# Warm-up matmuls, prologue row spreads, the tail of the x-scale reduction and the first hidden rows of the gated cross-attention and FFN kernel

A Trainium2 kernel in raw Bass, reviewed for correctness before it was run.

## The reference

~~~python
import numpy as np
import jax
import jax.numpy as jnp
def _softmax(x, axis=-1):
    return jax.nn.softmax(x, axis=axis)
def _gelu(x):
    return jax.nn.gelu(x, approximate=True)
def _silu(x):
    return jax.nn.silu(x)
def _sigmoid(x):
    return jax.nn.sigmoid(x)
def _layernorm(x, axis=-1, eps=1e-05):
    m = jnp.mean(x, axis=axis, keepdims=True)
    v = jnp.var(x, axis=axis, keepdims=True)
    return (x - m) / jnp.sqrt(v + eps)
def _scatter_add(tgt, idx, src, axis=0):
    return tgt.at[idx].add(src)
def _segment_sum(src, seg, n):
    return jax.ops.segment_sum(src, seg, n)
kernel_name = 'mk_flamingo_gated_d1_seqx_r2_5f55a1'
def setup_inputs(seed: int=0):
    np.random.seed(seed)
    _w = jnp.asarray
    def _rec_inputs():
        import jax
        import jax.numpy as jnp
        _rk = jax.random.key(seed)
        x = -0.000125 + 0.9999 * jax.random.normal(jax.random.fold_in(_rk, 1), (8, 512, 512), jnp.float32)
        _lenS = 512 - jax.random.randint(jax.random.fold_in(_rk, 7), (8,), 0, max(1, 512 // 4) + 1, jnp.int32)
        _lenS2 = 512 - jax.random.randint(jax.random.fold_in(_rk, 8), (8,), 0, max(1, 512 // 4) + 1, jnp.int32)
        _ctx_1024P = jax.random.normal(jax.random.fold_in(_rk, 11), (8, 16, 512), jnp.float32)
        _ctx_1024c = jax.random.dirichlet(jax.random.fold_in(_rk, 511), 0.3 * jnp.ones((16,), jnp.float32), (8, 512))
        _ctx_1024t = jnp.einsum('bsk,bkd->bsd', _ctx_1024c, _ctx_1024P)
        _ctx_1024t = _ctx_1024t * jax.lax.rsqrt(jnp.mean(jnp.square(_ctx_1024t)) + 1e-12) * 0.953939
        ctx_1024 = -1.52775e-05 + 0.999936 * (_ctx_1024t + 0.3 * jax.random.normal(jax.random.fold_in(_rk, 611), (8, 512, 512), jnp.float32))
        _g = jax.random.normal(jax.random.fold_in(_rk, 9001), (2, 1), jnp.float32)
        _g = jnp.sign(_g) * jnp.maximum(jnp.abs(_g), 1.0) + (_g == 0) * 1.0
        g_xattn = _g[0]
        g_ffn = _g[1]
        return (x, ctx_1024, g_xattn, g_ffn)
    x, ctx_1024, g_xattn, g_ffn = _rec_inputs()
    def _L0_xattn_setup():
        import jax, jax.numpy as jnp
        import numpy as np
        N_HEADS = 4
        IN_FEATURES = 512
        def _channel_attention(qm, km, vm, scale):
            b, n, c = qm.shape
            d = c // N_HEADS
            qh = qm.reshape(b, n, N_HEADS, d).transpose(0, 2, 3, 1)
            kh = km.reshape(b, n, N_HEADS, d).transpose(0, 2, 3, 1)
            vh = vm.reshape(b, n, N_HEADS, d).transpose(0, 2, 3, 1)
            scores = jnp.einsum('bhdn,bhen->bhde', qh, kh) * scale
            attn = jax.nn.softmax(scores, axis=-1)
            out = jnp.einsum('bhde,bhen->bhdn', attn, vh)
            return out.transpose(0, 3, 1, 2).reshape(b, n, c)
        key = jax.random.key(seed)
        ks = jax.random.split(key, 20)
        B, HW, C = (2, 8192, 512)
        inp = {'q': jax.random.normal(ks[0], (B, HW, C), dtype=jnp.float32), 'k': jax.random.normal(ks[1], (B, HW, C), dtype=jnp.float32), 'v': jax.random.normal(ks[2], (B, HW, C), dtype=jnp.float32)}
        names = ['wqg', 'bqg', 'wkg', 'bkg', 'wvg', 'bvg', 'wql', 'bql', 'wkl', 'bkl', 'wvl', 'bvl', 'wp', 'bp']
        for i, n in enumerate(names):
            inp[n] = jax.random.normal(ks[3 + i], (C,), dtype=jnp.float32)
        return inp
    _L0_xattn_all = _L0_xattn_setup()
    _L0_xattn_in = {k: v for k, v in _L0_xattn_all.items() if k in ('wqg', 'bqg', 'wkg', 'bkg', 'wvg', 'bvg', 'wql', 'bql', 'wkl', 'bkl', 'wvl', 'bvl', 'wp', 'bp')}
    del _L0_xattn_all
    def _L0_ffn_setup():
        import jax, jax.numpy as jnp
        import numpy as np
        QP = 127.0
        MIN_RANGE = 1e-06
        def _ste_round(x):
            return x + jax.lax.stop_gradient(jnp.round(x) - x)
        def _quant_per_tensor(x):
            scale = jnp.maximum(jnp.max(jnp.abs(x)), MIN_RANGE) / QP
            return (_ste_round(x / scale), scale)
        def _qlinear(x2d, w, b):
            xq, sx = _quant_per_tensor(x2d)
            wq, sw = _quant_per_tensor(w)
            out = jnp.matmul(xq, wq.T) + b[None, :]
            return out * (sw * sx)
        key = jax.random.key(seed)
        k = jax.random.split(key, 5)
        B, N, D, H = (8, 512, 512, 2048)
        return {'x': jax.random.normal(k[0], (B, N, D), dtype=jnp.float32), 'w1': jax.random.normal(k[1], (H, D), dtype=jnp.float32) * 0.02, 'b1': jax.random.normal(k[2], (H,), dtype=jnp.float32) * 0.02, 'w2': jax.random.normal(k[3], (D, H), dtype=jnp.float32) * 0.02, 'b2': jax.random.normal(k[4], (D,), dtype=jnp.float32) * 0.02}
    _L0_ffn_all = _L0_ffn_setup()
    _L0_ffn_in = {k: v for k, v in _L0_ffn_all.items() if k in ('w1', 'b1', 'w2', 'b2')}
    del _L0_ffn_all
    return {'x': x, 'ctx_1024': ctx_1024, 'g_xattn': g_xattn, 'g_ffn': g_ffn, 'L0_xattn_wqg': _L0_xattn_in['wqg'], 'L0_xattn_bqg': _L0_xattn_in['bqg'], 'L0_xattn_wkg': _L0_xattn_in['wkg'], 'L0_xattn_bkg': _L0_xattn_in['bkg'], 'L0_xattn_wvg': _L0_xattn_in['wvg'], 'L0_xattn_bvg': _L0_xattn_in['bvg'], 'L0_xattn_wql': _L0_xattn_in['wql'], 'L0_xattn_bql': _L0_xattn_in['bql'], 'L0_xattn_wkl': _L0_xattn_in['wkl'], 'L0_xattn_bkl': _L0_xattn_in['bkl'], 'L0_xattn_wvl': _L0_xattn_in['wvl'], 'L0_xattn_bvl': _L0_xattn_in['bvl'], 'L0_xattn_wp': _L0_xattn_in['wp'], 'L0_xattn_bp': _L0_xattn_in['bp'], 'L0_ffn_w1': _L0_ffn_in['w1'], 'L0_ffn_b1': _L0_ffn_in['b1'], 'L0_ffn_w2': _L0_ffn_in['w2'], 'L0_ffn_b2': _L0_ffn_in['b2']}
def reference(x, ctx_1024, g_xattn, g_ffn, L0_xattn_wqg, L0_xattn_bqg, L0_xattn_wkg, L0_xattn_bkg, L0_xattn_wvg, L0_xattn_bvg, L0_xattn_wql, L0_xattn_bql, L0_xattn_wkl, L0_xattn_bkl, L0_xattn_wvl, L0_xattn_bvl, L0_xattn_wp, L0_xattn_bp, L0_ffn_w1, L0_ffn_b1, L0_ffn_w2, L0_ffn_b2):
    import jax
    import jax.numpy as jnp
    def _L0_xattn_ref(q, k, v, wqg, bqg, wkg, bkg, wvg, bvg, wql, bql, wkl, bkl, wvl, bvl, wp, bp):
        import jax, jax.numpy as jnp
        import numpy as np
        N_HEADS = 4
        IN_FEATURES = 512
        def _channel_attention(qm, km, vm, scale):
            b, n, c = qm.shape
            d = c // N_HEADS
            qh = qm.reshape(b, n, N_HEADS, d).transpose(0, 2, 3, 1)
            kh = km.reshape(b, n, N_HEADS, d).transpose(0, 2, 3, 1)
            vh = vm.reshape(b, n, N_HEADS, d).transpose(0, 2, 3, 1)
            scores = jnp.einsum('bhdn,bhen->bhde', qh, kh) * scale
            attn = jax.nn.softmax(scores, axis=-1)
            out = jnp.einsum('bhde,bhen->bhdn', attn, vh)
            return out.transpose(0, 3, 1, 2).reshape(b, n, c)
        scale = IN_FEATURES ** (-0.5)
        att_global = _channel_attention(q * wqg + bqg, k * wkg + bkg, v * wvg + bvg, scale)
        att_local = _channel_attention(q * wql + bql, k * wkl + bkl, v * wvl + bvl, scale)
        att = att_global + att_local
        return 2.0 * att * wp + bp
    def _L0_ffn_ref(x, w1, b1, w2, b2):
        import jax, jax.numpy as jnp
        import numpy as np
        QP = 127.0
        MIN_RANGE = 1e-06
        def _ste_round(x):
            return x + jax.lax.stop_gradient(jnp.round(x) - x)
        def _quant_per_tensor(x):
            scale = jnp.maximum(jnp.max(jnp.abs(x)), MIN_RANGE) / QP
            return (_ste_round(x / scale), scale)
        def _qlinear(x2d, w, b):
            xq, sx = _quant_per_tensor(x2d)
            wq, sw = _quant_per_tensor(w)
            out = jnp.matmul(xq, wq.T) + b[None, :]
            return out * (sw * sx)
        B, N, D = x.shape
        h = _qlinear(x.reshape(-1, D), w1, b1)
        h = jax.nn.gelu(h, approximate=False)
        o = _qlinear(h, w2, b2)
        return o.reshape(B, N, -1)
    x = x + jnp.tanh(g_xattn[0]) * _L0_xattn_ref(_layernorm(x, axis=-1), ctx_1024, ctx_1024, L0_xattn_wqg, L0_xattn_bqg, L0_xattn_wkg, L0_xattn_bkg, L0_xattn_wvg, L0_xattn_bvg, L0_xattn_wql, L0_xattn_bql, L0_xattn_wkl, L0_xattn_bkl, L0_xattn_wvl, L0_xattn_bvl, L0_xattn_wp, L0_xattn_bp)
    x = x + jnp.tanh(g_ffn[0]) * _L0_ffn_ref(_layernorm(x, axis=-1), L0_ffn_w1, L0_ffn_b1, L0_ffn_w2, L0_ffn_b2)
    return x
_drawn_inputs = setup_inputs
def setup_inputs(seed=0):
    import zlib
    import numpy as np
    out = dict(_drawn_inputs(seed))
    spreads = {}
    factors = {}
    for name, (base, spread) in spreads.items():
        noise = np.random.default_rng([zlib.crc32(name.encode()), seed]).standard_normal(out[name].shape)
        drawn = base * np.exp(spread * noise) if base else spread * noise
        out[name] = jnp.asarray(drawn.astype(out[name].dtype))
    for name, factor in factors.items():
        out[name] = (out[name] * factor).astype(out[name].dtype)
    return out
~~~

## The kernel before

This version passed the check below.

Parts that the change does not touch are left out, as marked.

~~~python
from contextlib import ExitStack
import concourse.bass as bass
from concourse import mybir
P = 128
F32 = mybir.dt.float32
BF16 = mybir.dt.bfloat16
F16 = mybir.dt.float16
I16 = mybir.dt.int16
ALU = mybir.AluOpType
ACT = mybir.ActivationFunctionType
AX = mybir.AxisListType
EPS = 1e-5
QP = 127.0
MIN_RANGE = 1e-6
MAGIC = 12582912.0
def gated_xattn_ffn(nc, x, ctx, ctxT, gates, cols, turned, b2, rows, blocks, w1T, w2T, out):
    B, N, D = x.shape
    HID = w1T.shape[1]
    NH = D // P
    NT = N // P
    KH = HID // P
    T = B * NT
    SCALE = float(D) ** -0.5
    PIECES = 8
    PW = NH * HID // PIECES
    SLOTS = 3
    CH = 4
    CW = KH // CH * N
    SPILLED = B - SLOTS
    MAXIMA = B * CH - 2 + 2 * KH // CH
    PAIR = 2 * P + 1
    PLAIN = 1
    HK = KH // 2
    HN = N // 2
# ... lines 35 to 40 left out
    spill = nc.dram_tensor("spilled_hidden", (SPILLED * CH, P, CW), F32, kind="Internal").ap()
    with ExitStack() as es:
        def sb(name, shape, dt):
            return es.enter_context(nc.sbuf_tensor(name, shape, dt))
        def sem(name):
            return es.enter_context(nc.semaphore(name))
        X = sb("X", [P, B, NT, D], F32)
# ... lines 48 to 83 left out
        RUNS = NT * NH // 2 - 1
# ... lines 85 to 115 left out
        WQ, BQ, WV, BV = \
            [[colv[:, (4 * g + c) * NH:(4 * g + c + 1) * NH] for g in range(2)] for c in range(4)]
        WP = colv[:, 8 * NH:9 * NH]
        B1 = colv[:, 9 * NH:9 * NH + KH]
        PS = es.enter_context(nc.psum_tensor("PS", [P, 8, 512], F32))
# ... lines 121 to 127 left out
        OUT_BANK = [0, 1, 6, 7]
        def spread(bank):
            return PS[:, bank, 0:P]
        H_BANK = [0, 1, 2, 3, 6, 7]
        def hidden_bank(s, h):
            return H_BANK[(KH * s + h) % len(H_BANK)]
        assert KH * SLOTS % len(H_BANK) == 0
        psX = PS[:, 4:6, :].bitcast(BF16).rearrange("p a (k n) -> p (a k) n", n=N)
        cols_in, gates_in, rows_in, blocks_in, b2_in = (sem(n) for n in
            ("cols_in", "gates_in", "rows_in", "blocks_in", "b2_in"))
        spread_done, scaled = sem("spread_done"), sem("scaled")
        x_in = [sem(f"x_in{b}") for b in range(B)]
        k_in = [sem(f"k_in{s}") for s in range(2)]
        cT_in = [sem(f"cT_in{s}") for s in range(2)]
        first_in = sem("first_in")
        w1_in = [sem(f"w1_in{k}") for k in range(NH)]
        w2_in = [sem(f"w2_in{n}") for n in range(2)]
        zeroed = sem("zeroed")
        ident_ready = sem("ident_ready")
        ones_ready = sem("ones_ready")
        consts = sem("consts")
        tanh_ready = sem("tanh_ready")
        setup = sem("setup")
        bn_done, aggr_done, ln_step, nmr_done = (sem(n) for n in ("bn_done", "aggr_done", "ln_step", "nmr_done"))
        q_done, ks_step, g_done, sk_done, rh_done = (sem(n) for n in
            ("q_done", "ks_step", "g_done", "sk_done", "rh_done"))
        yf_done, x0_done = sem("yf_done"), sem("x0_done")
        w1a_step = sem("w1a_step")
        kc_done, ya_done, w1v_done = sem("kc_done"), sem("ya_done"), sem("w1v_done")
        a_done, aT_done, L_done, r_done = (sem(n) for n in ("a_done", "aT_done", "L_done", "r_done"))
        gw_done, s_done, exp_done = (sem(n) for n in ("gw_done", "s_done", "exp_done"))
        rz_done, rw_done, en_done, t_done, tn_done, tl_done = (sem(n) for n in
# ... lines 160 to 224 left out
        LAST_BANK = (3, 4, 6)
# ... lines 226 to 236 left out
        TURN = {product: n + 1 for n, product in enumerate(m for p in range(PLAIN, B) for m in order(p))}
# ... lines 238 to 332 left out
        def _(pool):
# ... lines 334 to 338 left out
            nc.gpsimd.memset(first_row, 0.0).then_inc(zeroed, 1)
            nc.gpsimd.memset(ones, 1.0).then_inc(ones_ready, 1)
            for s in range(2):
                nc.gpsimd.memset(k_sb[s][:, :, :, P:P + 1], 1.0).then_inc(consts, 1)
            pool.wait_ge(zeroed, 3)
            nc.gpsimd.affine_select(out=ident[:, :], in_=ident[:, :], compare_op=ALU.not_equal, fill=1.0, base=0,
                                    pattern=[[-1, P]], channel_multiplier=1).then_inc(ident_ready, 1)
            for g in range(2):
                nc.gpsimd.memset(sel[:, 32 * g + NH:32 * g + 2 * NH], 1.0).then_inc(consts, 1)
# ... lines 348 to 350 left out
            def rstd_x(b):
                pool.wait_ge(aggr_done, 4 * b + 4)
                wait(pool, q_done, 4 * b)
                nc.gpsimd.tensor_scalar(ve1[:, :], mv[:, :, 1], EPS, 1.0, ALU.add, ALU.mult).then_inc(ln_step, 1)
                nc.gpsimd.tensor_scalar(nmean1[:, :], mv[:, :, 0], -1.0, 1.0, ALU.mult, ALU.mult).then_inc(ln_step, 1)
                pool.wait_ge(ln_step, 3 * b + 2)
                nc.gpsimd.tensor_tensor(rstd1[:, :], ve1[:, :], half[:, 0:NT], ALU.pow).then_inc(ln_step, 1)
                pool.wait_ge(ln_step, 3 * b + 3)
                nc.gpsimd.tensor_tensor(nmr1[:, :], nmean1[:, :], rstd1[:, :], ALU.mult).then_inc(nmr_done, 1)
            def key_sum(b):
                pool.wait_ge(k_in[b % 2], key_loads(b))
                wait(pool, sk_done, b)
                total = ksum.rearrange("p (a h) e -> p a h e", a=2)
                nc.gpsimd.tensor_tensor(total, key_tile(b, 0), key_tile(b, 1), ALU.add).then_inc(ks_step, 1)
                for i in range(2, NT):
                    pool.wait_ge(ks_step, 3 * b + i - 1)
                    nc.gpsimd.tensor_tensor(total, total, key_tile(b, i), ALU.add).then_inc(ks_step, 1)
            def key_rows(b):
                pool.wait_ge(kc_done, b - 1)
                nc.gpsimd.tensor_tensor(Rh[0:64, :], Rh[0:64, :], rowc[0:64, :], ALU.mult).then_inc(rh_done, 1)
            def weighted(b):
                pool.wait_ge(rz_done, b + 1)
                nc.gpsimd.tensor_tensor(rw[:, :], rZ[:, :], wp2[:, :], ALU.mult).then_inc(rw_done, 1)
                pool.wait_ge(rw_done, b + 1)
                for j in range(2 * NH):
                    nc.gpsimd.tensor_scalar(E_sb[:, j, :], E_sb[:, j, :], rw[:, j:j + 1], 1.0,
                                            ALU.mult, ALU.mult).then_inc(en_done, 1)
            def rstd_out(b):
                if b < B - 1:
                    pool.wait_ge(sq_done, 4 * b + 4)
                    nc.gpsimd.tensor_scalar(ve2[:, 4 * b:4 * b + 4], ssq[:, 4 * b:4 * b + 4], 1.0 / D, EPS,
                                            ALU.mult, ALU.add).then_inc(ve_done, 1)
                if b < B - 1:
                    pool.wait_ge(ve_done, b + 1)
                else:
                    pool.wait_ge(last_ve, 1)
                nc.gpsimd.tensor_tensor(rstd[:, 4 * b:4 * b + 4], ve2[:, 4 * b:4 * b + 4], half[:, 0:4],
                                        ALU.pow).then_inc(rstd_done, 1)
            def quantise_w1(q):
                pool.wait_ge(w1_step, 4 * NH + 4)
                w = w_stage[:, q * PW:q * PW + PW]
                nc.gpsimd.tensor_scalar(w, w, ISW1, MAGIC, ALU.mult, ALU.add).then_inc(w1y_done, 1)
                pool.wait_ge(w1y_done, q + 1)
                nc.gpsimd.tensor_scalar(w1q[:, q * PW:q * PW + PW], w, -MAGIC, 1.0, ALU.add, ALU.mult).then_inc(w1q_done, 1)
            pool.wait_ge(consts, 9)
            for b in range(-2, B + 1):
                if b + 2 < B:
                    rstd_x(b + 2)
                if b == B - 2:
                    pool.wait_ge(g_done, B - 1)
                    pool.wait_ge(ks_step, 3 * (B - 1))
                    pool.wait_ge(nm_done, NT)
                    pool.wait_ge(rstd_done, 1)
                    for i in range(NT):
                        nc.gpsimd.tensor_scalar(y_first[:, i].rearrange("p k d -> p (k d)"), X[:, 0, i, :],
                                                nmean[:, i:i + 1], rstd[:, i:i + 1], ALU.add, ALU.mult).then_inc(yf_done, 1)
                if 1 <= b < B - 1:
                    key_rows(b + 1)
                if b + 2 < B:
                    key_sum(b + 2)
                if 1 <= b < B:
                    rstd_out(b - 1)
                if b == B - 2:
                    quantise_w1(0)
                    quantise_w1(1)
                    pool.wait_ge(en_done, 8 * B)
                    for q in range(2, 5):
                        quantise_w1(q)
                if b == B - 1:
                    for q in range(5, PIECES - 1):
                        quantise_w1(q)
                if b == B:
                    rstd_out(b - 1)
                if 0 <= b < B - 2:
                    weighted(b + 1)
            pool.wait_ge(xs_step, 4)
            nc.gpsimd.tensor_tensor(XROOT, XALL, half[:, 0:1], ALU.pow).then_inc(xs_pow, 1)
            pool.wait_ge(w2_step, 8)
            pool.wait_ge(mxd_done, B)
            for n, q in enumerate(range(CH)):
                w = w_stage[:, q * CW:(q + 1) * CW]
# ... lines 432 to 435 left out
            pool.wait_ge(w2q_done, CH)
            pool.wait_ge(h_done, KH * (B - 2))
            nc.gpsimd.tensor_tensor(T3, B22, B12, ALU.subtract).then_inc(weight_sums, 1)
            pool.wait_ge(weight_sums, 1)
            pool.wait_ge(h_done, KH * (B - 1))
            nc.gpsimd.tensor_tensor(T2, T3, B11, ALU.add).then_inc(weight_sums, 1)
        @block.scalar
        def _(act):
            act.dma_start(row_vectors, rows).then_inc(rows_in, 16)
            act.dma_start(colv[:, :], cols).then_inc(cols_in, 16)
            act.dma_start(tg[:, :], gates.to_broadcast([P, 2])).then_inc(gates_in, 16)
# ... lines 447 to 450 left out
            def squares(b, tiles):
                out = q_sb[0].rearrange("p i h d -> p i (h d)") if b == B - 1 else sq_sb
                if b < B - 1:
                    wait(act, mxd_done, b)
                if b < B - 2:
                    act.wait_ge(x2_done, 4 * b + 4)
# ... lines 457 to 486 left out
            def normalise(b):
                act.wait_ge(nmr_done, b + 1)
                wait(act, g_done, b - 1)
                for i in range(NT if b > 1 else 2):
                    nc.scalar.activation(q_sb[b % 2][:, i].rearrange("p h d -> p (h d)"), X[:, b, i, :], ACT.Identity,
                                         scale=rstd1[:, i:i + 1], bias=nmr1[:, i:i + 1]).then_inc(q_done, 1)
            def exponentials(b):
                wait(act, t_done, b)
                wait(act, rz_done, b)
                for j in range(2 * NH):
                    act.wait_ge(s_done, 8 * b + j + 1)
                    nc.scalar.activation(E_sb[:, j, :], S_sb[:, j, :], ACT.Exp, scale=-1.0, bias=nb[:, j:j + 1],
                                         accum_out=Z[:, j:j + 1]).then_inc(exp_done, 1)
            def quantise_last_w1():
                act.wait_ge(w1_step, 4 * NH + 4)
                w = w_stage[:, (PIECES - 1) * PW:PIECES * PW]
                nc.scalar.activation(w, w, ACT.Copy, scale=ISW1, bias=MAGIC).then_inc(w1a_step, 1)
                act.wait_ge(w1a_step, 1)
                nc.scalar.activation(w1q[:, (PIECES - 1) * PW:PIECES * PW], w, ACT.Copy, scale=1.0,
                                     bias=-MAGIC).then_inc(w1v_done, 1)
            normalise(0)
            act.wait_ge(cols_in, 16)
            act.wait_ge(spread_done, 1)
            for g in range(2):
                for h in range(NH):
                    nc.scalar.activation(W2o[:, NH * g + h, :], PS[:, 2 + g, h * P:(h + 1) * P], ACT.Copy,
                                         scale=WQ[g][:, h:h + 1]).then_inc(scaled, 1)
            left_rows(0)
            normalise(1)
            exponentials(0)
            for g in range(2):
                nc.scalar.activation(bvb[:, NH * g:NH * g + NH, :],
                                     BV[g].rearrange("p (h r) -> p h r", r=1).to_broadcast([P, NH, P]),
                                     ACT.Copy).then_inc(scaled, 1)
            nc.scalar.activation(bpt, psC, ACT.Copy, scale=tg[:, 0:1]).then_inc(scaled, 1)
            for b in range(B):
                weights_out(b)
                if 1 <= b < B - 1:
                    key_copy(b + 1)
                if b + 1 < B:
                    left_rows(b + 1)
                local_out(b)
                if b + 2 < B:
                    normalise(b + 2)
                if b + 1 < B:
                    exponentials(b + 1)
                if b == B - 2:
# ... lines 534 to 542 left out
            act.wait_ge(xT_done, 1)
            act.wait_ge(xs_step, 5)
            for k in (1, 3):
                nc.scalar.activation(ring16[:, 3, k * N:(k + 1) * N], PS[:, 2 + k, :], ACT.Copy,
                                     scale=ISX).then_inc(ya_done, 1)
            act.wait_ge(scales, 1)
            def group(g, s, turn, last):
                act.wait_ge(spilled[s], 16 * CH * turn + 1)
                for h in range(KH):
# ... lines 552 to 556 left out
                    if g == 2 and h % (KH // CH) == 0:
                        act.wait_ge(w2q_done, c + 1)
                    act.wait_ge(h_done, KH * g + h + 1)
                    nc.scalar.activation(ring[:, s * CH + c, (h % CH) * N:(h % CH + 1) * N], PS[:, hidden_bank(s, h), :], ACT.Gelu,
                                         scale=SC1, bias=bias1[:, h:h + 1]).then_inc(gelu_done, 1)
            groups(act, group)
            act.wait_ge(h_done, KH * B)
            act.dma_start(b2t, b2.to_broadcast([P, D])).then_inc(b2_in, 16)
            act.wait_ge(hscale, 1)
# ... lines 566 to 585 left out
                nc.scalar.activation(split(A22(p)), numbers(p, 1, 1), ACT.Copy).then_inc(a22_done, 1)
            for p in range(PLAIN + 1):
                rows_of(p)
            plain_a12(PLAIN)
            for p in range(PLAIN + 1, B):
                rows_of(p)
                plain_a22(p - 1)
                plain_a12(p)
            plain_a22(B - 1)
        @block.vector
        def _(dve):
            V = nc.vector
            dve.sem_inc(out_done, 2 * NT)
            def normalise(b):
                dve.wait_ge(nmr_done, b + 1)
                for i in (2, 3):
                    V.tensor_scalar(q_sb[b % 2][:, i].rearrange("p h d -> p (h d)"), X[:, b, i, :], rstd1[:, i:i + 1],
                                    nmr1[:, i:i + 1], ALU.mult, ALU.add).then_inc(q_done, 1)
            def tile_statistics(b, tiles):
                for i in tiles:
                    if i == 0:
                        dve.wait_ge(first_in if b == 0 else x_in[b], 16)
                        wait(dve, aggr_done, 4 * b)
                    if b == 0 and i == 2:
                        dve.wait_ge(x_in[0], 16)
# ... lines 611 to 646 left out
            def largest_square(b):
                dve.wait_ge(sq_done, 4 * b + 4)
                V.tensor_reduce(mxd[:, 4 * b:4 * b + 4], sq_sb, AX.X, ALU.max).then_inc(mxd_done, 1)
            def largest_of_tiles(b, tiles):
                out = q_sb[0].rearrange("p i h d -> p i (h d)") if b == B - 1 else sq_sb
                for i in tiles:
                    dve.wait_ge(sq_done, 4 * b + i + 1)
                    mm = V.tensor_reduce(mxd[:, 4 * b + i:4 * b + i + 1], out[:, i], AX.X, ALU.max)
                if NT - 1 in tiles:
                    mm.then_inc(mxd_done, 1)
            def w1_max(pieces):
                for n in pieces:
                    dve.wait_ge(w1_in[n // 4], 16)
                    V.tensor_reduce(w1max[:, n:n + 1], w_stage[:, n * HID // 4:(n + 1) * HID // 4], AX.X, ALU.max,
                                    apply_absolute_value=True).then_inc(w1_step, 1)
            def w1_scale():
                dve.wait_ge(w1_all, 1)
# ... lines 664 to 707 left out
            def weight_constants():
                dve.wait_ge(cols_in, 16)
                dve.wait_ge(tanh_ready, 1)
                for g in range(2):
                    V.tensor_scalar(wp2[:, NH * g:NH * g + NH], WP, 2.0, tg[:, 0:1], ALU.mult, ALU.mult)
                dve.wait_ge(ident_ready, 1)
                V.tensor_copy(identb[:, :], ident[:, :]).then_inc(setup, 1)
                dve.wait_ge(setup, 1)
# ... lines 716 to 720 left out
            for b in range(-1, B):
# ... lines 722 to 730 left out
                if b == B - 2:
                    dve.wait_ge(w1_step, 4 * NH)
                    V.tensor_reduce(W1MAX, w1max, AX.X, ALU.max).then_inc(w1_step, 1)
                if 1 <= b < B - 1:
                    largest_square(b - 1)
# ... lines 736 to 748 left out
                elif b >= 0:
                    constant_row(b)
                    if b == B - 2:
                        w1_scale()
                    value_weights(b)
                if b + 1 < B:
                    scores(b + 1)
                if b == -1:
                    half_weighted(0)
                    tile_statistics(2, range(0, 1))
                    half_weighted(1)
                    tile_statistics(2, range(1, 2))
                if b >= 0:
                    add_product(b, range(NT - 1))
                    if b == 0:
                        w1_max(range(1, 3))
                    if b + 1 < B:
                        reciprocals(b + 1)
                    if b + 2 == B:
                        weighted(b + 1)
                    add_product(b, range(NT - 1, NT))
                    if b == 0:
                        w1_max(range(3, 5))
            largest_of_tiles(B - 1, range(1))
            dve.wait_ge(ve_done, B - 1)
            V.reciprocal(recs[:, 0:T - 4], ve2[:, 0:T - 4]).then_inc(early_step, 1)
            dve.wait_ge(mxd_done, B - 1)
            dve.wait_ge(early_step, 1)
            V.tensor_tensor(mxd[:, 0:T - 4], mxd[:, 0:T - 4], recs[:, 0:T - 4], ALU.mult).then_inc(early_step, 1)
            largest_of_tiles(B - 1, range(1, NT - 1))
            dve.wait_ge(sq_done, T)
            V.tensor_scalar(ve2[:, T - 4:T], ssq[:, T - 4:T], 1.0 / D, EPS, ALU.mult, ALU.add).then_inc(last_ve, 1)
            largest_of_tiles(B - 1, range(NT - 1, NT))
            dve.wait_ge(last_ve, 1)
            V.reciprocal(recs[:, T - 4:T], ve2[:, T - 4:T]).then_inc(xs_step, 1)
            dve.wait_ge(mxd_done, B)
            dve.wait_ge(xs_step, 1)
            V.tensor_tensor(mxd[:, T - 4:T], mxd[:, T - 4:T], recs[:, T - 4:T], ALU.mult).then_inc(xs_step, 1)
            dve.wait_ge(early_step, 2)
            dve.wait_ge(xs_step, 2)
            V.tensor_reduce(XMAX, mxd[:, :], AX.X, ALU.max).then_inc(xs_step, 1)
            dve.wait_ge(x_all, 1)
            V.tensor_reduce(XALL, spread(0), AX.X, ALU.max).then_inc(xs_step, 1)
            dve.wait_ge(xs_pow, 1)
            dve.wait_ge(rstd_done, B)
            V.tensor_scalar(ISX, XROOT, QP, QP / MIN_RANGE, ALU.mult, ALU.min).then_inc(xs_step, 1)
            dve.wait_ge(xs_step, 5)
            def x_scale():
                V.reciprocal(SX, ISX).then_inc(xs_step, 1)
                dve.wait_ge(xs_step, 6)
                V.tensor_tensor(SC1, SX, SW1, ALU.mult).then_inc(xs_step, 1)
                dve.wait_ge(xs_step, 7)
                V.tensor_scalar(bias1[:, :], B1, SC1, None, ALU.mult).then_inc(scales, 1)
            def quantise_first():
                yt = ring16[:, 3, 0:NH * N].rearrange("p (k n) -> p k n", k=NH)
                def shifted(k):
                    V.tensor_scalar(yt[:, k], PS[:, 2 + k, :], ISX, None, ALU.mult).then_inc(y_done, 2)
                def integers(k):
                    if k % 2 == 0:
                        dve.wait_ge(y_done, k + 2)
                    else:
                        dve.wait_ge(ya_done, (k + 1) // 2)
                    V.tensor_copy(xqT[:, 0, k], yt[:, k]).then_inc(x0_done, 1)
                dve.wait_ge(xT_done, 1)
                dve.wait_ge(o_done, 4 * B)
                shifted(0)
                integers(0)
                shifted(2)
                for k in range(1, NH):
                    integers(k)
            def quantise_x(g, s, turn):
                if isinstance(g, int) and g == 2:
                    s = 1
                    dve.wait_ge(xT_done, 2)
                    dve.wait_ge(xq_done, 4)
                else:
                    dve.wait_ge(spilled[s], 16 * CH * turn + 1)
                if isinstance(g, int) and g >= SLOTS:
                    dve.wait_ge(hm_done, CH * (g - SLOTS + 1) + 1)
                dve.wait_ge(xs_step, 8)
                yt = ring16[:, s * CH + 3, 0:NT * D].rearrange("p (i d) -> p i d", i=NT)
                xq = ring[:, s * CH + 2, 0:CW // 2].bitcast(BF16)
# ... lines 831 to 836 left out
            def evacuate(g, s):
                dve.wait_ge(xT_done, g + 1)
                for n in range(2):
                    V.tensor_copy(xqT[:, s, 2 * n:2 * n + 2], psX[:, 2 * n:2 * n + 2]).then_inc(xqT_done, 1)
            def group_max(g, s, c):
                if isinstance(g, int) and g == B - 1 and c >= CH - 2:
                    for k in range(KH // CH):
                        n = (c - (CH - 2)) * (KH // CH) + k
                        dve.wait_ge(gelu_done, KH * B - 2 * KH // CH + n + 1 + len(H_BANK))
                        V.tensor_reduce(hmax[:, B * CH - 2 + n:B * CH - 1 + n],
                                        ring[:, s * CH + c, k * N:(k + 1) * N], AX.X, ALU.max,
                                        apply_absolute_value=True).then_inc(hm_done, 1)
                    return
                dve.wait_ge(gelu_done, KH * g + (c + 1) * KH // CH + len(H_BANK))
                V.tensor_reduce(hmax[:, bass.ds(CH * g + c, 1)], ring[:, s * CH + c, :], AX.X, ALU.max,
                                apply_absolute_value=True).then_inc(hm_done, 1)
            quantise_first()
            x_scale()
            V.tensor_scalar(rstd[:, :], rstd[:, :], ISX, None, ALU.mult).then_inc(xs_step, 1)
            quantise_x(1, 1, 0)
            for k in range(CH - 1):
# ... lines 858 to 860 left out
            dve.wait_ge(w2_step, 4)
            V.tensor_reduce(W2MAX, w2max4, AX.X, ALU.max).then_inc(w2_step, 1)
            quantise_x(2, 2, 0)
            dve.wait_ge(w2_all, 1)
            V.tensor_reduce(W2ALL, spread(4), AX.X, ALU.max).then_inc(w2_step, 1)
            dve.wait_ge(w2_step, 6)
            V.tensor_scalar(SW2, W2ALL, MIN_RANGE, 1.0 / QP, ALU.max, ALU.mult).then_inc(w2_step, 1)
            dve.wait_ge(w2_step, 7)
            V.reciprocal(ISW2, SW2).then_inc(w2_step, 1)
            def group(g, s, turn, last):
                if g > 1 and not last:
# ... lines 872 to 881 left out
            dve.wait_ge(hm_done, MAXIMA + 1)
            V.tensor_reduce(HMAX, hmax[:, :], AX.X, ALU.max).then_inc(hs_step, 1)
            dve.wait_ge(h_all, 1)
            V.tensor_reduce(HALL, spread(5), AX.X, ALU.max).then_inc(hs_step, 1)
# ... lines 886 to 1008 left out
                dve.wait_ge(xb_done, 2 * B)
                for j in range(2):
                    dve.wait_ge(multiplied, TURN[p, 4] + j)
                    x = X[:, g, 2 + j, 0:HN]
                    V.scalar_tensor_tensor(x, sums_of(p, 1)[:, j], SC2, x, ALU.mult, ALU.add).then_inc(added, 1)
            dve.wait_ge(b2_done, 1)
            positions(dve, position)
        @block.tensor
        def _(pe):
            def keep_warm(n, bank=2):
                for _ in range(n):
                    nc.tensor.matmul(PS[:, bank, 0:P], ident[:, :], ident[:, :], start=True, stop=True)
            def across(bank, column):
                return nc.tensor.transpose(spread(bank), column.to_broadcast([P, P]), ident[:, :])
            def gram(b):
                pe.wait_ge(k_in[b % 2], key_loads(b))
                pe.wait_ge(q_done, 4 * b + 4)
                for h in range(NH):
                    if h % 2 == 0:
                        wait(pe, x2_done, 4 * (b - 2) + h // 2 + 1)
                    for i in range(NT):
                        first = h % 2 * P
                        mm = nc.tensor.matmul(PS[:, h // 2, h % 2 * (P + 1):h % 2 * (P + 1) + P + 1], q_sb[b % 2][:, i, h, :],
                                              k_sb[b % 2][:, i, h // 2, first:first + P + 1],
                                              start=(i == 0), stop=(i == NT - 1))
                mm.then_inc(g_done, 1)
            def key_sums(b):
                wait(pe, s_done, 8 * b)
                pe.wait_ge(ks_step, 3 * b + 3)
                nc.tensor.matmul(psK, sel, ksum.rearrange("p h e -> p (h e)"), start=True, stop=True).then_inc(sk_done, 1)
            def turn_columns(b):
                pe.wait_ge(a_done, b + 1)
                nc.tensor.transpose(psA, acol[:, 0:64], ident[:, :]).then_inc(aT_done, 1)
            def rank_terms(b):
                pe.wait_ge(L_done, b + 1)
                pe.wait_ge(rh_done, b + 1)
                for g in range(2):
                    mm = nc.tensor.matmul(PS[:, 4 + g, :], L_sb[32 * g:32 * g + 32, :], Rh[32 * g:32 * g + 32, :],
                                          start=True, stop=True)
                mm.then_inc(r_done, 1)
            def turn_weights(b):
                wait(pe, m_done, 4 * b)
                wait(pe, tn_done, 2 * b)
                for j in range(2 * NH):
                    if j % 2 == 0:
                        pe.wait_ge(en_done, 8 * b + j + 2)
                    mm = nc.tensor.transpose(psT[:, j, :], E_sb[:, j, :], ident[:, :])
                mm.then_inc(t_done, 1)
            def constant_sums(b):
                pe.wait_ge(tn_done, 2 * b + 2)
                pe.wait_ge(scaled, 2 * NH + 3)
                wait(pe, x2_done, 4 * b)
                for h in range(NH):
                    for g in range(2):
                        mm = nc.tensor.matmul(psC[:, h * P:(h + 1) * P], bvb[:, NH * g + h, :], Tn_sb[:, NH * g + h, :],
                                              start=(g == 0), stop=(g == 1))
                mm.then_inc(c_done, 1)
            def value_product(b):
                pe.wait_ge(row_done, b + 1)
# ... lines 1068 to 1070 left out
                for i in range(NT):
                    if b == B - 2 and OUT_BANK[i] == 6:
                        pe.wait_ge(w1_step, 4 * NH + 2)
                    nc.tensor.matmul(PS[:, OUT_BANK[i], :], first_row[32 * i:32 * i + 32, :], c_sb[32 * i:32 * i + 32, :],
                                     start=True, stop=False)
                pe.wait_ge(cT_in[b % 2], loads(b))
                pe.wait_ge(m_done, 4 * b + 4)
                for i in range(NT):
                    for h in range(NH):
                        mm = nc.tensor.matmul(PS[:, OUT_BANK[i], h * P:(h + 1) * P], cT_sb[b % 2][:, h, i, :],
                                              M_sb[b % 2][:, h, :], start=False, stop=(h == NH - 1))
                    mm.then_inc(o_done, 1)
            pe.wait_ge(ident_ready, 1)
            keep_warm(8, 6)
            pe.wait_ge(ones_ready, 1)
            pe.wait_ge(rows_in, 16)
            for n, bank in enumerate((2, 3, 7)):
                mm = nc.tensor.matmul(PS[:, bank, :], ones[0:1, :], row_vectors[:, n * D:(n + 1) * D], start=True, stop=True)
            mm.then_inc(spread_done, 1)
            keep_warm(2, 6)
            pe.wait_ge(nmr_done, 1)
            keep_warm(2, 6)
            pe.wait_ge(consts, 9)
            for b in range(-1, B):
                if b + 1 < B:
                    gram(b + 1)
                if b == B - 1:
                    pe.wait_ge(scaled, 2 * NH)
                    pe.wait_ge(m_done, 4 * b)
                    pe.wait_ge(tn_done, 2 * b)
                    keep_warm(4, 2)
                if b >= 0:
                    turn_weights(b)
                if b == B - 1:
                    pe.wait_ge(s_done, 8 * B)
                    keep_warm(4, 4)
                if b + 1 < B:
                    key_sums(b + 1)
                    turn_columns(b + 1)
                if b >= 0:
                    constant_sums(b)
                if b == B - 2:
                    pe.wait_ge(w1_step, 4 * NH + 1)
                    across(6, W1MAX).then_inc(w1_all, 1)
                if b + 1 < B:
                    rank_terms(b + 1)
                if b >= 0:
                    value_product(b)
            def transposes(g, s):
                if g == 1:
                    pe.wait_ge(x0_done, NH)
                pe.wait_ge(xqT_done, 2 * g - 1)
                if g == 2:
                    s = 1
                xq = ring[:, s * CH + 2, 0:CW // 2].bitcast(BF16).rearrange("p (i k d) -> p i k d", i=NT, k=NH)
                for i in range(NT):
                    pe.wait_ge(xq_done, 4 * (g - 1) + i + 1)
                    for k in range(NH):
                        mm = nc.tensor.transpose(psX[:, k, i * P:(i + 1) * P], xq[:, i, k, :], identb[:, :])
                mm.then_inc(xT_done, 1)
            pe.sem_inc(gelu_done, len(H_BANK))
            w1v = w1q[:, :].rearrange("p (k n) -> p k n", k=NH)
# ... lines 1133 to 1135 left out
            for i in range(NT):
                pe.wait_ge(yf_done, i + 1)
                for k in range(NH):
                    mm = nc.tensor.transpose(PS[:, 2 + k, i * P:(i + 1) * P], y_first[:, i, k, :], ident[:, :])
            mm.then_inc(xT_done, 1)
            pe.wait_ge(x2_done, 4 * B)
            keep_warm(3, 1)
            pe.wait_ge(sq_done, 4 * B)
            keep_warm(4, 1)
            pe.wait_ge(xs_step, 3)
            across(0, XMAX).then_inc(x_all, 1)
            keep_warm(3, 1)
            pe.wait_ge(xs_step, 4)
            keep_warm(4, 1)
            pe.wait_ge(xs_step, 5)
            keep_warm(2, 1)
            pe.wait_ge(w1q_done, PIECES - 1)
            pe.wait_ge(w1v_done, 1)
            def group(g, s, turn, last):
                for h in range(KH):
                    if g == 1 and h == 1:
                        pe.wait_ge(xqT_done, 3)
                        pe.wait_ge(w2_step, 5)
                        across(4, W2MAX).then_inc(w2_all, 1)
                    if h == (KH // 2 if g == 0 else KH // 4 if g == 1 else 3 * KH // 4) and not last:
                        if g == 1:
                            pe.wait_ge(w2_step, 6)
                        transposes(g + 1, (s + 1) % SLOTS)
                    pe.wait_ge(gelu_done, KH * g + h + 1)
                    for k in range(NH):
                        if h == 0 and g == 0:
                            pe.wait_ge(x0_done, k + 1)
                        elif h == 0 and k % 2 == 0:
                            pe.wait_ge(xqT_done, 2 * g + k // 2)
                        mm = nc.tensor.matmul(PS[:, hidden_bank(s, h), :], w1v[:, k, h * P:(h + 1) * P], xqT[:, s, k, :],
                                              start=(k == 0), stop=(k == NH - 1))
                    mm.then_inc(h_done, 1)
            groups(pe, group)
            pe.wait_ge(w2q_done, 4)
            for k in range(KH // CH):
                pe.wait_ge(gelu_done, KH * B - KH // CH + k + 1 + len(H_BANK))
                keep_warm(1, 4)
            pe.wait_ge(hm_done, MAXIMA)
            keep_warm(1, 4)
            pe.wait_ge(hs_step, 1)
# ... lines 1181 to 1184 left out
            def plain(p, par):
                pe.wait_ge(out_done, NT * (p + 1))
                for c in range(CH):
# ... lines 1188 to 1190 left out
                    for k, i in pairs:
# ... lines 1192 to 1200 left out
                        if kk == KH - 1:
                            mm.then_inc(product_done, 1)
                    if c < CH - 1:
                        mm.then_inc(hq_used[c], 1)
            def product(p, bank, left, right, start):
                for j in range(2):
                    for k in range(HK):
# ... lines 1208 to 1210 left out
                    if (p, j) == (B - 1, 0) and right is T4:
                        mm.then_inc(multiplied, 1)
                mm.then_inc(multiplied, 1)
            def product_4(p):
                pe.wait_ge(weight_sums, 3)
# ... lines 1216 to 1254 left out
_OUT = ((8, 512, 512), "float32")
def kernel(**inputs):
# ... lines 1257 to 1261 left out
    B, N, D = v["x"].shape
    NH = D // P
# ... lines 1264 to 1298 left out
    args = [nc.dram_tensor(n, a.shape, mb.dt.from_np(a.dtype), kind="ExternalInput").ap() for n, a in arrays.items()]
    args.append(nc.dram_tensor("out_0", _OUT[0], mb.dt.from_np(np.dtype(_OUT[1])), kind="ExternalOutput").ap())
# ... lines 1301 to 1304 left out
~~~

## The change

The change keeps TensorE busy from the start with matmuls over a preset strip of `w1q`, issued before `ident` is ready, and moves the third row spread out of the prologue to just before its consumer. It shortens the path to the activation scale: the last batches' statistics and reciprocals run earlier, and the final multiply and max become one `tensor_tensor_reduce`. The first three hidden rows of group 0 are interleaved over k, so that each quantised slice of x is used as soon as it exists. One key sum on GpSimd is also held until the second normalisation is done.

~~~diff
--- before.py
+++ after.py
@@ -143,8 +143,9 @@
         w1_in = [sem(f"w1_in{k}") for k in range(NH)]
         w2_in = [sem(f"w2_in{n}") for n in range(2)]
         zeroed = sem("zeroed")
         ident_ready = sem("ident_ready")
+        warm_ready = sem("warm_ready")
         ones_ready = sem("ones_ready")
         consts = sem("consts")
         tanh_ready = sem("tanh_ready")
         setup = sem("setup")
@@ -359,8 +360,10 @@
                 nc.gpsimd.tensor_tensor(nmr1[:, :], nmean1[:, :], rstd1[:, :], ALU.mult).then_inc(nmr_done, 1)
             def key_sum(b):
                 pool.wait_ge(k_in[b % 2], key_loads(b))
                 wait(pool, sk_done, b)
+                if b == 1:
+                    pool.wait_ge(q_done, 4 * b + 4)
                 total = ksum.rearrange("p (a h) e -> p a h e", a=2)
                 nc.gpsimd.tensor_tensor(total, key_tile(b, 0), key_tile(b, 1), ALU.add).then_inc(ks_step, 1)
                 for i in range(2, NT):
                     pool.wait_ge(ks_step, 3 * b + i - 1)
@@ -407,16 +410,18 @@
                 if 1 <= b < B - 1:
                     key_rows(b + 1)
                 if b + 2 < B:
                     key_sum(b + 2)
-                if 1 <= b < B:
+                if 1 <= b < B - 1:
                     rstd_out(b - 1)
                 if b == B - 2:
                     quantise_w1(0)
                     quantise_w1(1)
                     pool.wait_ge(en_done, 8 * B)
-                    for q in range(2, 5):
+                    for q in range(2, 4):
                         quantise_w1(q)
+                    rstd_out(b)
+                    quantise_w1(4)
                 if b == B - 1:
                     for q in range(5, PIECES - 1):
                         quantise_w1(q)
                 if b == B:
@@ -505,9 +510,9 @@
                 nc.scalar.activation(w1q[:, (PIECES - 1) * PW:PIECES * PW], w, ACT.Copy, scale=1.0,
                                      bias=-MAGIC).then_inc(w1v_done, 1)
             normalise(0)
             act.wait_ge(cols_in, 16)
-            act.wait_ge(spread_done, 1)
+            act.wait_ge(spread_done, 2)
             for g in range(2):
                 for h in range(NH):
                     nc.scalar.activation(W2o[:, NH * g + h, :], PS[:, 2 + g, h * P:(h + 1) * P], ACT.Copy,
                                          scale=WQ[g][:, h:h + 1]).then_inc(scaled, 1)
@@ -517,8 +522,9 @@
             for g in range(2):
                 nc.scalar.activation(bvb[:, NH * g:NH * g + NH, :],
                                      BV[g].rearrange("p (h r) -> p h r", r=1).to_broadcast([P, NH, P]),
                                      ACT.Copy).then_inc(scaled, 1)
+            act.wait_ge(spread_done, 3)
             nc.scalar.activation(bpt, psC, ACT.Copy, scale=tg[:, 0:1]).then_inc(scaled, 1)
             for b in range(B):
                 weights_out(b)
                 if 1 <= b < B - 1:
@@ -594,8 +600,9 @@
             plain_a22(B - 1)
         @block.vector
         def _(dve):
             V = nc.vector
+            V.memset(w1q[:, 0:N], 1.0).then_inc(warm_ready, 1)
             dve.sem_inc(out_done, 2 * NT)
             def normalise(b):
                 dve.wait_ge(nmr_done, b + 1)
                 for i in (2, 3):
@@ -757,8 +764,11 @@
                     half_weighted(0)
                     tile_statistics(2, range(0, 1))
                     half_weighted(1)
                     tile_statistics(2, range(1, 2))
+                if b == B - 1:
+                    dve.wait_ge(ve_done, B - 1)
+                    V.reciprocal(recs[:, 0:T - 4], ve2[:, 0:T - 4]).then_inc(early_step, 1)
                 if b >= 0:
                     add_product(b, range(NT - 1))
                     if b == 0:
                         w1_max(range(1, 3))
@@ -768,26 +778,19 @@
                         weighted(b + 1)
                     add_product(b, range(NT - 1, NT))
                     if b == 0:
                         w1_max(range(3, 5))
-            largest_of_tiles(B - 1, range(1))
-            dve.wait_ge(ve_done, B - 1)
-            V.reciprocal(recs[:, 0:T - 4], ve2[:, 0:T - 4]).then_inc(early_step, 1)
-            dve.wait_ge(mxd_done, B - 1)
-            dve.wait_ge(early_step, 1)
-            V.tensor_tensor(mxd[:, 0:T - 4], mxd[:, 0:T - 4], recs[:, 0:T - 4], ALU.mult).then_inc(early_step, 1)
-            largest_of_tiles(B - 1, range(1, NT - 1))
+            largest_of_tiles(B - 1, range(2))
             dve.wait_ge(sq_done, T)
             V.tensor_scalar(ve2[:, T - 4:T], ssq[:, T - 4:T], 1.0 / D, EPS, ALU.mult, ALU.add).then_inc(last_ve, 1)
+            largest_of_tiles(B - 1, range(2, 3))
+            dve.wait_ge(last_ve, 1)
+            V.reciprocal(recs[:, T - 4:T], ve2[:, T - 4:T]).then_inc(xs_step, 2)
             largest_of_tiles(B - 1, range(NT - 1, NT))
-            dve.wait_ge(last_ve, 1)
-            V.reciprocal(recs[:, T - 4:T], ve2[:, T - 4:T]).then_inc(xs_step, 1)
+            dve.wait_ge(early_step, 1)
+            dve.wait_ge(xs_step, 2)
             dve.wait_ge(mxd_done, B)
-            dve.wait_ge(xs_step, 1)
-            V.tensor_tensor(mxd[:, T - 4:T], mxd[:, T - 4:T], recs[:, T - 4:T], ALU.mult).then_inc(xs_step, 1)
-            dve.wait_ge(early_step, 2)
-            dve.wait_ge(xs_step, 2)
-            V.tensor_reduce(XMAX, mxd[:, :], AX.X, ALU.max).then_inc(xs_step, 1)
+            V.tensor_tensor_reduce(mxd[:, :], mxd[:, :], recs[:, :], 1.0, 0.0, ALU.mult, ALU.max, XMAX).then_inc(xs_step, 1)
             dve.wait_ge(x_all, 1)
             V.tensor_reduce(XALL, spread(0), AX.X, ALU.max).then_inc(xs_step, 1)
             dve.wait_ge(xs_pow, 1)
             dve.wait_ge(rstd_done, B)
@@ -812,11 +815,12 @@
                 dve.wait_ge(xT_done, 1)
                 dve.wait_ge(o_done, 4 * B)
                 shifted(0)
                 integers(0)
+                integers(1)
                 shifted(2)
-                for k in range(1, NH):
-                    integers(k)
+                integers(2)
+                integers(3)
             def quantise_x(g, s, turn):
                 if isinstance(g, int) and g == 2:
                     s = 1
                     dve.wait_ge(xT_done, 2)
@@ -1017,8 +1021,11 @@
         def _(pe):
             def keep_warm(n, bank=2):
                 for _ in range(n):
                     nc.tensor.matmul(PS[:, bank, 0:P], ident[:, :], ident[:, :], start=True, stop=True)
+            def occupy(n):
+                for _ in range(n):
+                    nc.tensor.matmul(PS[:, 6, :], w1q[:, 0:P], w1q[:, 0:N], start=True, stop=True)
             def across(bank, column):
                 return nc.tensor.transpose(spread(bank), column.to_broadcast([P, P]), ident[:, :])
             def gram(b):
                 pe.wait_ge(k_in[b % 2], key_loads(b))
@@ -1079,18 +1086,22 @@
                     for h in range(NH):
                         mm = nc.tensor.matmul(PS[:, OUT_BANK[i], h * P:(h + 1) * P], cT_sb[b % 2][:, h, i, :],
                                               M_sb[b % 2][:, h, :], start=False, stop=(h == NH - 1))
                     mm.then_inc(o_done, 1)
-            pe.wait_ge(ident_ready, 1)
-            keep_warm(8, 6)
+            def spread_row(bank, n):
+                nc.tensor.matmul(PS[:, bank, :], ones[0:1, :], row_vectors[:, n * D:(n + 1) * D],
+                                 start=True, stop=True).then_inc(spread_done, 1)
+            pe.wait_ge(warm_ready, 1)
+            occupy(13)
             pe.wait_ge(ones_ready, 1)
             pe.wait_ge(rows_in, 16)
-            for n, bank in enumerate((2, 3, 7)):
-                mm = nc.tensor.matmul(PS[:, bank, :], ones[0:1, :], row_vectors[:, n * D:(n + 1) * D], start=True, stop=True)
-            mm.then_inc(spread_done, 1)
-            keep_warm(2, 6)
+            spread_row(2, 0)
+            occupy(2)
+            spread_row(3, 1)
+            occupy(2)
             pe.wait_ge(nmr_done, 1)
-            keep_warm(2, 6)
+            occupy(3)
+            pe.wait_ge(ident_ready, 1)
             pe.wait_ge(consts, 9)
             for b in range(-1, B):
                 if b + 1 < B:
                     gram(b + 1)
@@ -1098,16 +1109,20 @@
                     pe.wait_ge(scaled, 2 * NH)
                     pe.wait_ge(m_done, 4 * b)
                     pe.wait_ge(tn_done, 2 * b)
                     keep_warm(4, 2)
+                if b == 0:
+                    spread_row(7, 2)
                 if b >= 0:
                     turn_weights(b)
                 if b == B - 1:
                     pe.wait_ge(s_done, 8 * B)
                     keep_warm(4, 4)
                 if b + 1 < B:
                     key_sums(b + 1)
                     turn_columns(b + 1)
+                if b == -1:
+                    occupy(2)
                 if b >= 0:
                     constant_sums(b)
                 if b == B - 2:
                     pe.wait_ge(w1_step, 4 * NH + 1)
@@ -1150,10 +1165,22 @@
             pe.wait_ge(xs_step, 5)
             keep_warm(2, 1)
             pe.wait_ge(w1q_done, PIECES - 1)
             pe.wait_ge(w1v_done, 1)
+            FIRST = 3
+            def first_rows(s):
+                for k in range(NH):
+                    pe.wait_ge(x0_done, k + 1)
+                    for h in range(FIRST):
+                        mm = nc.tensor.matmul(PS[:, hidden_bank(s, h), :], w1v[:, k, h * P:(h + 1) * P], xqT[:, s, k, :],
+                                              start=(k == 0), stop=(k == NH - 1))
+                        if k == NH - 1:
+                            mm.then_inc(h_done, 1)
             def group(g, s, turn, last):
-                for h in range(KH):
+                if g == 0:
+                    pe.wait_ge(gelu_done, FIRST)
+                    first_rows(s)
+                for h in range(FIRST if g == 0 else 0, KH):
                     if g == 1 and h == 1:
                         pe.wait_ge(xqT_done, 3)
                         pe.wait_ge(w2_step, 5)
                         across(4, W2MAX).then_inc(w2_all, 1)
@@ -1162,11 +1189,9 @@
                             pe.wait_ge(w2_step, 6)
                         transposes(g + 1, (s + 1) % SLOTS)
                     pe.wait_ge(gelu_done, KH * g + h + 1)
                     for k in range(NH):
-                        if h == 0 and g == 0:
-                            pe.wait_ge(x0_done, k + 1)
-                        elif h == 0 and k % 2 == 0:
+                        if h == 0 and k % 2 == 0:
                             pe.wait_ge(xqT_done, 2 * g + k // 2)
                         mm = nc.tensor.matmul(PS[:, hidden_bank(s, h), :], w1v[:, k, h * P:(h + 1) * P], xqT[:, s, k, :],
                                               start=(k == 0), stop=(k == NH - 1))
                     mm.then_inc(h_done, 1)
~~~

## The check

The check is the build for the chip, then a run in the instruction-level simulator with its race detector on. The run must end, and the outputs must be finite and agree with the reference within bounds. The ways it can end:

A. it passes
B. a data race: two accesses to the same memory (SBUF, PSUM or DRAM) that nothing orders, a PSUM bank conflict among them
C. a semaphore race: a wait that different increments can meet, or an increment or clear that is not ordered with a wait and can change what the wait sees
D. deadlock or hang: instructions wait on each other for ever, whether the build finds the cycle, the simulator stops, or the run times out
E. NaN or inf turns up in an output or on the way
F. wrong values: finite, but they differ from the reference by more than the check allows
G. a read of memory that was never written or still holds another tile's data, or an access out of bounds
H. the build refuses the kernel: no space, an operand or instruction that the hardware rules do not allow, or a check of the builder such as low-precision accumulation
I. the chip stops the program with an error

## The review, before the run

**Late third spread (least trusted).** `spread_row(7, 2)` now reads `ones` and `row_vectors` at `b == 0`, after `gram(1)`.
- Both names are used without a tensor slice, so they are probably views of larger storage whose definition is not shown. If something written early, with no order against that late read, overlays them, this is a race. `E_sb` or `S_sb` would be such overlays. Buffers first written after `turn_weights(0)` are safe.
- Another hidden wait on `spread_done` at 1 would now pass too early. Only ScalarE's waits are visible, and they became 2 and 3.
- Bank 7 itself is ordered. `bpt` waits for `spread_done` 3, and `constant_sums(0)` waits for `scaled` 2*NH+3 = 11 = 8 + 2 + 1.
- There is no cycle. PE needs `q_done` 8 to get there, and ScalarE supplies its share in `normalise(1)`, before it waits.

**`w1q` as warm-up data.**
- VectorE's memset is ordered to PE by `warm_ready`.
- The last `occupy` is in iteration -1. GpSimd overwrites the strip only after `w1_step` 4*NH+4, which follows PE's `across(6, W1MAX)` through `w1_all`. Both the WAR and the WAW are ordered.
- The 128-column stationary operand and 512-column moving operand fill exactly one bank.

**Bank 6.**
- `occupy(2)` after `turn_columns(0)` would destroy `psA` or `psK` if either lived there.
- The old code already ran `across(6, W1MAX)` between `turn_columns(B-1)` and the `L_done` wait, so neither can be in bank 6. The next writer, `value_product(0)`, is also PE.

**GpSimd `key_sum(1)`.**
- It waits for `q_done` 8, which `rstd_x(2)` needed right afterwards anyway.
- `nmr_done` 2 is issued before it. PE's `gram(1)` needs the same 8 before `key_sums(1)`, so no visible consumer of `ks_step` 6 precedes it.

**`rstd_out` moved.**
- Calls are 0..B-3 in the loop, B-2 between w1 pieces 3 and 4, and B-1 at the end. That is B increments of `rstd_done` and B-1 of `ve_done`, in order.
- VectorE now waits for `ve_done` B-1 inside iteration B-1. GpSimd needs `en_done` 8*B and the w1 scale, both from iteration B-2, and `sq_done` 4(B-1).
- Those squares depend on `x2_done` of batch B-2 and `mxd_done` B-2, both earlier on VectorE. No cycle found.

**x scale.**
- `xs_step` counts 2 for the reciprocal, 3 for XMAX, 4 for XALL and 5 for ISX, as before. An increment of 2 already occurs on `y_done`.
- `recs` is fully written: `early_step` 1 covers the first T-4 columns, `xs_step` 2 the rest. `mxd_done` B covers all maxima.
- Products are nonnegative, so a start value of 0.0 with max gives the old result. The remaining doubt is whether the builder accepts this operand order with a max reduction.

**`quantise_first`.** `integers(1)` needs only ScalarE's first `ya_done`, and `integers(2)` needs `y_done` 4. `x0_done` still rises in the order 0..3.

**`first_rows`.**
- `FIRST = 3` maps to banks 0, 1 and 2. `gelu_done` starts at 6, so the wait for 3 passes.
- Bank 0 was read for XALL before `xs_step` 4. Bank 1 held only warm-up after `x2_done` 4*B.
- Bank 2 holds slice 0 of the transposed x. `shifted(0)` reads it, and `integers(0)` follows through `y_done` 2, so `x0_done` 1 frees it.
- Row 3 uses bank 3 only after `x0_done` 4, which covers ScalarE's read.
- The three accumulation groups lie in separate banks, so `start` in one cannot clear another's written bits, as the Trainium skill's PSUM page requires.
- `h_done` rises three times in row order. The loop resumes at 3, so group 0 still gives 16, and `transposes(1, …)` at h == 8 is still reached.

The visible counts and orders close. What is left is the hidden storage of `row_vectors` and `ones`, and the new reduction call.

A 0.73, B 0.10, C 0.02, D 0.03, E 0.01, F 0.03, G 0.02, H 0.05, I 0.01

Forecast: A

## The result

The version passed the check. It also gave the right result on a Trainium2 chip.

## Which parts matter

Each of these was run through the same check:

- the change without its part at lines 772 to 818 (from `largest_of_tiles(B - 1, range(1))`) of the kernel before: failed with a data race ("RaceCondition: Single-core race (core 0) / READ(small) without proper synchronization with prior op WRITE(small) which is DVE instruction #359, but this READ is only synchronized with DVE instructions through #354. / Prior Instruction I-1944 : DVE Reciprocal wait:S[ve_done]>=7 out=[dt.float32@small_set+493:[[528, 128], [1, 28]]] in=[dt.float32@small_set+301:[[528, 128], [1, 28]]]  update:S[early_step]++1")
- the change without its part at lines 1110 to 1168 (from `if b >= 0:`) of the kernel before: passed the check

## Why

The sizes are B = 8, NT = NH = 4, KH = 16, T = 32.

**x scale.** The reciprocal of columns 0:28 of `ve2` moved into VectorE's last loop trip, and the tail lost its own copy. `early_step` therefore rises once, and `dve.wait_ge(early_step, 1)` can only mean that this reciprocal is done.

The run without lines 772 to 818 shows how the two halves depend on each other. The early reciprocal stays, the old tail writes `recs[:, 0:T - 4]` a second time, and `early_step` reaches 2 with that write and 3 with the old multiply. The old `dve.wait_ge(early_step, 1)` is already met by the first reciprocal, so nothing orders the multiply after the second. The message fits: the prior op is a Reciprocal with `S[ve_done]>=7` and `[1, 28]`, which are B-1 and T-4. It does not name the reader; the multiply after that wait is the one that fits. With the multiply as the reader, the message also shows that VectorE's program order alone does not satisfy the race detector.

In the new tail, `xs_step` 2 covers the last four columns and `mxd_done` 8 covers the maxima. The reciprocal's increment of 2 makes up for the dropped multiply, so XMAX still brings 3, as `pe.wait_ge(xs_step, 3)` expects. With an increment of 1, VectorE would stop at `dve.wait_ge(xs_step, 2)`, because the next raiser stands behind that wait (not run). The maxima are of squares and the products are nonnegative, so the 0.0 start of the max is harmless.

**`rstd_out(6)`.** GpSimd runs it after `pool.wait_ge(en_done, 8 * B)`. Its own `weighted` covers batches 1 to 6, so the last eight increments must come from VectorE's `weighted(7)` in trip 6. VectorE waits for `ve_done` 7 only in trip 7, after that call. Put before `add_product` in trip 6, the wait would stand ahead of `weighted(7)`, and the two engines would hang (not run).

**`first_rows`.** Group 0 writes its first three rows to banks 0, 1 and 2. Bank 2 still holds slice 0 of the transposed x, but `x0_done` 1 follows `shifted(0)` through `y_done`. Group 0 touches bank 3 only from row 3, after `x0_done` 4, which covers ScalarE's read of slice 1. With `FIRST = 4`, bank 3 would be written after `x0_done` 1 only, with that read unordered (not run).

Three groups are open at once, each in its own bank. By the Trainium skill's page "PSUM — Partial Sum Buffer", a starting matmul clears written bits only in its own bank. `h_done` still counts 16 for group 0.

The run without lines 1110 to 1168 drops `first_rows` and the `occupy(2)` of trip -1, and passes. The new order of `quantise_first` therefore also works with the old row loop, since `x0_done` keeps its order 0 to 3.

**Spreads.** `spread_done` now rises three times. ScalarE waits for 2 before it reads banks 2 and 3, and for 3 before `psC`. `constant_sums(0)` waits for `scaled` 11 = 8 + 2 + 1, so `psC` has been copied to `bpt` first. ScalarE runs `normalise(1)` before its wait, so PE's `gram(1)` ahead of the third spread can finish.

**Warm-up.** `warm_ready` orders the memset of `w1q` before `occupy`. The quantised weights come only after `w1_step` 20, which follows PE's `across(6, W1MAX)`.

**Not settled.** The need for the hold on `key_sum(1)` and any gain in time are not shown. The storage behind `row_vectors` and `ones` is in left-out lines; only the pass and the right result on the chip speak for it.

## On a chip

A simulator pass leaves open whether same-engine ordering and PSUM banks behave on silicon as modelled; the Trainium skill's page "VectorE: DVE Perf Modes" says a read straight after a write on VectorE can be stale without a semaphore. Here a Trainium2 run also gave the right result, so that is answered for that run. Whether the warm-up matmuls save any time rests on nothing shown.

## The review in hindsight

The forecast was right. The step that carried it was counting `xs_step` through 2, 3, 4 and 5, together with the bank-by-bank account of `first_rows`, where `x0_done` 1 frees bank 2 and `x0_done` 4 frees bank 3.

There is one real gap. The review says "`early_step` 1 covers the first T-4 columns" without saying why. It holds only because the second reciprocal left the tail, and the run that keeps the old tail races on a reciprocal of those columns. The diff shows both halves: one `then_inc(early_step, 1)` added in the loop and two removed below it, the reciprocal's and the multiply's.

The place named as least trusted, the late third spread, turned out sound. That doubt rested on storage in left-out lines, so ranking it first was fair. The doubt about `tensor_tensor_reduce` is also closed by the pass.

## What to carry to other kernels

When an instruction that raises a semaphore moves earlier, check that the old copy is gone. Two raisers let a wait for 1 be met by the wrong write, and here the race detector refused that even on one engine. When several steps are fused into one, recount every later wait on that semaphore, make up for the missing increment, and check that the added increment meets no wait too early. When accumulation groups that each begin with `start` on the same partitions are interleaved, give each its own bank and check what each bank still holds when the group's first matmul lands.
